# A change to a kernel

A Trainium2 kernel in raw Bass. Each change is traced through the code before it is run; then its result is given, and at the end why.

## The inputs

From the reference program:

~~~python
kernel_name = 'mk_vit_tower_d1_tok_img256_r4_f80869'
~~~

The reference program's inputs, by name, type and shape:

~~~text
x: float32 [16, 1, 224, 224]
L0_tok_W: float32 [64, 64]
L0_tok_b: float32 [64]
L0_attn_W_ih: float32 [64, 64]
L0_attn_W_hh: float32 [64, 64]
L0_attn_b_ih: float32 [64]
L0_attn_b_hh: float32 [64]
L0_ffn_gate_w: float32 [64, 16]
L0_ffn_gate_b: float32 [16]
L0_ffn_w1: float32 [16, 64, 128]
L0_ffn_b1: float32 [16, 128]
L0_ffn_w2: float32 [16, 128, 64]
L0_ffn_b2: float32 [16, 64]
L0_ffn_gamma: float32 [64]
L0_ffn_beta: float32 [64]
~~~

## The kernel

This version passes the check below. Parts that the changes do not touch are left out, as marked.

~~~python
import concourse.bass as bass
from concourse import mybir
from contextlib import ExitStack
def vit_tower_kernel(nc, x_in, tok, cell_w, cell_b, gate_w, gate_b,
                     w1, b1, w2, b2, gamma, beta, out):
    f32 = mybir.dt.float32
    f32r = mybir.dt.float32r
    i32 = mybir.dt.int32
    ALU = mybir.AluOpType
    ACT = mybir.ActivationFunctionType
    X = mybir.AxisListType.X
    D = cell_w.shape[2]
    STEPS = out.shape[0]
    P = out.shape[1]
    TILES = out.shape[2]
    TOK = P * TILES
    HALF = TOK // 2
    E = w1.shape[1]
    Q = E // 2
    F = w1.shape[2]
    K_IN = tok.shape[1] - 1
    PAIRS = (TILES + 1) // 2
    EVEN = 2 * PAIRS
    FIRST = P * PAIRS
    REST = TOK - FIRST
    EPS = 1e-5
    FAR = -1.0e30
    RING = 4
    LANES = 3
    PARTS = 4
    assert 2 * D == 128 and F == 128 and FIRST <= 512 and HALF <= 512 and EVEN * D <= 512
    assert Q % RING == 0 and (STEPS - 4) % 2 == 0
    gates_dram = nc.dram_tensor("gates_dram", (STEPS, E, EVEN * P), f32)
    h2_dram = nc.dram_tensor("h2_dram", (STEPS, P, TILES, D + 1), f32)
    ctx = ExitStack()
    with ctx:
        def sb(name, shape, dt=f32):
            return ctx.enter_context(nc.sbuf_tensor(name, shape, dt))
        def ps(name, banks):
            return ctx.enter_context(nc.psum_tensor(name, [128, 512 * banks], f32))
        def sem(name):
            return ctx.enter_context(nc.semaphore(name))
        tokt = sb("tokt", [D, K_IN + 1])
        tokw = sb("tokw", [K_IN + 1, D + 1])
# ... lines 45 to 52 left out
        b1c = sb("b1c", [F, E])
# ... lines 54 to 62 left out
        fold = sb("fold", [2 * D, D + 1])
        half_fold = sb("half_fold", [2 * D, 2, D + 1])
        cen = sb("cen", [P, TILES, D])
        sq = sb("sq", [P, LANES, TILES, D + 1])
        var = sb("var", [P, LANES, TILES])
        inv_std = sb("inv_std", [P, LANES, TILES])
        xcur = sb("xcur", [K_IN + 1, TOK])
        h1 = [sb(f"h1_{i}", [P, TILES, D + 1]) for i in range(2)]
        xn1 = sb("xn1", [P, TILES, D])
        state = sb("state", [2 * D, 2, FIRST])
# ... lines 73 to 81 left out
        gt = sb("gt", [2 * E, FIRST])
        spread = [sb(f"spread{i}", [2 * D, Q, TOK]) for i in range(2)]
        hexp = [sb(f"hexp{i}", [F, TOK]) for i in range(RING)]
# ... lines 85 to 90 left out
        pZ = [ps(f"pZ{i}", 2) for i in range(2)]
        pO = ps("pO", 2)
        pA = ps("pA", 1)
        pB = ps("pB", 1)
        class Chain:
            def __init__(self, name, stages):
                self.sem, self.stages = sem(name), stages.split()
            def wait(self, eng, step, stage):
                eng.wait_ge(self.sem, step * len(self.stages) + self.stages.index(stage) + 1)
        EMBED = Chain("embed_stage", "h1 kept square var rstd norm turned xn1t_odd xn1t")
        MIX = Chain("mix_stage", "pre hid_odd hid hid_turned h2 square var rstd x2 hi lo "
                                 "turned_a turned_b xt_a xt_b")
        GATE = Chain("gate_stage", "logits hi_part biased max1 hit1 ranked1 first1 best1 without "
                                   "max2 hit2 ranked2 first2 best2 diff exp den p1 p2 g1 g2 gates turned gt")
        CLOSE = Chain("close_stage", "turned center square var rstd norm gamma out")
        def at(t, steady, first=None, fill=None):
            slot = fill if known(t, 0) else first if known(t, 1) else None
            return steady if slot is None else slot
        embed_loaded = sem("embed_weights_loaded")
        cell_loaded = sem("cell_weights_loaded")
        gate_loaded = sem("w1_and_gate_weights_loaded")
        experts_loaded = sem("expert_weights_loaded")
        xload = sem("x_loaded")
        consts = sem("constants_set")
        rb_set = sem("rb_set")
        rank_set = sem("rank_set")
        gw_split = sem("gate_w_split")
        w1_split = sem("w1_split")
        tokw_made = sem("centred_embed_weights")
        h2_stored = sem("h2_stored")
        h2_loaded = sem("h2_loaded")
        h2b_set = sem("h2b_set")
        gt_stored = sem("gates_stored")
        spread_in = [sem(f"spread_loaded_{i}") for i in range(PARTS)]
        z_ready = sem("z_ready")
        h_ready = sem("h_ready")
        y_ready = sem("y_ready")
        p_ready = sem("product_ready")
        summed = sem("product_summed")
        stored = sem("out_stored")
        def halves(tensor):
            return tensor[:, :].rearrange("p (b c) -> p b c", b=2)[:, :, 0:HALF]
        def tiles_of(bank):
            return bank[0:P, 0:TILES * D].rearrange("p (i d) -> p i d", d=D)
        def tiles_and_mean(bank):
            return bank[0:P, 0:TILES * (D + 1)].rearrange("p (i d) -> p i d", d=D + 1)
        def over_d(ap):
            return ap.unsqueeze(2).to_broadcast([P, TILES, D])
        def over_e(ap):
            return ap.unsqueeze(2).to_broadcast([P, TILES, E])
        def over_tiles(ap, n):
            return ap.unsqueeze(1).to_broadcast([P, TILES, n])
        def known(value, bound):
            return isinstance(value, int) and value < bound
        def run(eng, body):
            body(-2, 0, mix=True, embed=True)
            body(-1, 1, gate=True, mix=True, embed=True)
            body(0, 0, experts=True, gate=True, mix=True, embed=True)
            for t in range(1, STEPS - 3, 2):
                body(t, 1, experts=True, gate=True, mix=True, embed=True, close=True)
                body(t + 1, 0, experts=True, gate=True, mix=True, embed=True, close=True)
            body(STEPS - 3, 1, experts=True, gate=True, mix=True, close=True)
            body(STEPS - 2, 0, experts=True, gate=True, close=True)
            body(STEPS - 1, 1, experts=True, close=True)
# ... lines 155 to 161 left out
        CELL_LOADED = 16 * len(cell_loads)
        GATE_LOADED = 16 * len(gate_loads)
        EXPERTS_LOADED = 16 * len(expert_loads)
        fills = [(fold[:, 0:D], -1.0 / D), (fold[:, D:D + 1], 1.0 / D), (xcur[K_IN:K_IN + 1, :], 1.0),
                 (ident[:, :], 0.0), (sq[:, :, :, D:D + 1], EPS), (nhalf[:, :], -0.5), (state[:, :, :], 0.0),
                 (gates[:, :, :], 0.0), (half_fold[:, :, :], 0.0)]
        FOLD_SET, ONES_SET, EPS_SET, STATE_SET = 4, 5, 7, 9
        RANK_SET, IDENT_SET, HALVES_SET = len(fills) + 3, len(fills) + 4, len(fills) + 6
        @block.sync
        def _(sp):
            def load_x(s):
                if not known(s, 1):
                    EMBED.wait(sp, s - 1, "h1")
                sp.dma_start(xcur[0:K_IN, :], x_in[:, bass.ds(s * TOK, TOK)]).then_inc(xload, 16)
            def keep_h2(s):
                MIX.wait(sp, s, "h2")
                sp.dma_start(h2_dram[bass.ds(s, 1), :, :, :].rearrange("s p i d -> (s p) i d"),
                             h2[:, :, :]).then_inc(h2_stored, 16)
            def fetch_h2(s):
                sp.wait_ge(h2_stored, 16 * s + 16)
                sp.dma_start(h2c[:, :, :], h2_dram[bass.ds(s, 1), :, :, :].rearrange("s p i d -> (s p) i d"))\
                    .then_inc(h2_loaded, 16)
            def spread_gates(s, par):
                GATE.wait(sp, s, "gt")
                rows = gates_dram[bass.ds(s, 1), :, :].rearrange("s e (i c) -> (s e) i c", i=PAIRS)
                for k in range(2):
                    n = TILES // 2 + 1 - k
                    sp.dma_start(rows[:, 0:n, k * P:(k + 1) * P],
                                 gt[k * E:(k + 1) * E, 0:n * P].rearrange("e (i p) -> e i p", p=P))\
                        .then_inc(gt_stored, 16)
                sp.wait_ge(gt_stored, 32 * s + 32)
                if not known(s, 2):
                    sp.wait_ge(p_ready, (s - 1) * 2 * Q)
                for part in range(PARTS):
                    for k in range(2):
                        q0, n = part * (Q // PARTS), Q // PARTS
                        src = gates_dram[bass.ds(s, 1), :, 0:TOK].rearrange("s (q k) n -> k s q n", k=2)[k]
                        sp.dma_start(spread[par][k * D:(k + 1) * D, q0:q0 + n, :],
                                     src[:, q0:q0 + n, :].to_broadcast([D, n, TOK])).then_inc(spread_in[part], 16)
            def store(s):
                CLOSE.wait(sp, s, "out")
                sp.dma_start(out[bass.ds(s, 1), :, :, :].rearrange("s p i d -> (s p) i d"), yo[:, :, :])\
                    .then_inc(stored, 16)
            def body(t, par, experts=False, gate=False, mix=False, embed=False, close=False):
                if embed and (known(t, 0) or not known(t, 1)):
                    load_x(t + 3)
                if known(t, -1):
                    for dst, src in expert_loads:
                        sp.dma_start(dst, src).then_inc(experts_loaded, 16)
                if close:
                    fetch_h2(t - 1)
                if mix:
                    keep_h2(t + 2)
                if known(t, 0) and gate:
                    load_x(t + 4)
                if gate:
                    spread_gates(t + 1, 1 - par)
                if close:
                    store(t - 1)
            load_x(0)
            for dst, src in embed_loads:
                sp.dma_start(dst, src).then_inc(embed_loaded, 16)
            for dst, src in cell_loads:
                sp.dma_start(dst, src).then_inc(cell_loaded, 16)
            for dst, src in gate_loads:
                sp.dma_start(dst, src).then_inc(gate_loaded, 16)
            run(sp, body)
            fetch_h2(STEPS - 1)
            store(STEPS - 1)
            sp.wait_ge(stored, 16 * STEPS + 16)
        @block.gpsimd
        def _(pool):
            for k, (dst, value) in enumerate(fills[:2]):
                if k:
                    pool.wait_ge(consts, k)
                nc.gpsimd.memset(dst, value).then_inc(consts, 1)
            for k in range(2):
                pool.wait_ge(consts, 2 + k)
                rows = fold[k * D:(k + 1) * D, 0:D]
                nc.gpsimd.affine_select(out=rows, in_=rows, compare_op=ALU.not_equal, fill=1.0 - 1.0 / D,
                                        base=0, pattern=[[-1, D]], channel_multiplier=1).then_inc(consts, 1)
            for k, (dst, value) in enumerate(fills[2:]):
                pool.wait_ge(consts, FOLD_SET + k)
                nc.gpsimd.memset(dst, value).then_inc(consts, 1)
            pool.wait_ge(consts, RANK_SET - 1)
            nc.gpsimd.iota(rank_i[:, :], pattern=[[-1, E]], base=E, channel_multiplier=0).then_inc(consts, 1)
            pool.wait_ge(consts, RANK_SET)
            nc.gpsimd.affine_select(out=ident[:, :], in_=ident[:, :], compare_op=ALU.not_equal, fill=1.0,
                                    base=0, pattern=[[-1, 128]], channel_multiplier=1).then_inc(consts, 1)
            for k in range(2):
                pool.wait_ge(consts, IDENT_SET + k)
                rows = slice((1 - k) * D, (2 - k) * D)
                nc.gpsimd.tensor_copy(half_fold[rows, k, :], fold[rows, :]).then_inc(consts, 1)
            pool.wait_ge(consts, HALVES_SET)
            nc.gpsimd.memset(yo[:, :, :], 0.0).then_inc(stored, 16)
            def rstd(chain, s, lane):
                chain.wait(pool, s, "var")
                nc.gpsimd.tensor_tensor(inv_std[:, lane, :], var[:, lane, :], nhalf[:, :], ALU.pow)\
                    .then_inc(chain.sem, 1)
            def add_beta(s):
                pool.wait_ge(experts_loaded, EXPERTS_LOADED)
                pool.wait_ge(h2_loaded, 16 * s + 16)
                nc.gpsimd.tensor_tensor(h2b[:, :, :], h2c[:, :, 0:D], over_tiles(bet[:, :], D), ALU.add)\
                    .then_inc(h2b_set, 1)
                pool.wait_ge(h2b_set, 2 * s + 1)
                nc.gpsimd.tensor_tensor(h2b[:, :, :], h2b[:, :, :], h2c[:, :, D:D + 1].to_broadcast([P, TILES, D]),
                                        ALU.add).then_inc(h2b_set, 1)
            def close_out(s):
                CLOSE.wait(pool, s, "norm")
                nc.gpsimd.tensor_tensor(yn[:, :, :], yn[:, :, :], over_tiles(gam[:, :], D), ALU.mult)\
                    .then_inc(CLOSE.sem, 1)
                CLOSE.wait(pool, s, "gamma")
                pool.wait_ge(h2b_set, 2 * s + 2)
                pool.wait_ge(stored, 16 * s + 16)
                nc.gpsimd.tensor_tensor(yo[:, :, :], yn[:, :, :], h2b[:, :, :], ALU.add).then_inc(CLOSE.sem, 1)
            def body(t, par, experts=False, gate=False, mix=False, embed=False, close=False):
                if close:
                    add_beta(t - 1)
                if mix:
                    rstd(MIX, t + 2, 1)
                if close:
                    rstd(CLOSE, t - 1, 2)
                if embed:
                    rstd(EMBED, t + 3, 0)
                if close:
                    close_out(t - 1)
            rstd(EMBED, 0, 0)
            run(pool, body)
            add_beta(STEPS - 1)
            rstd(CLOSE, STEPS - 1, 2)
            close_out(STEPS - 1)
        @block.scalar
        def _(act):
            def keep_h1(s, par):
                EMBED.wait(act, s, "h1")
                if not known(s, 2):
                    MIX.wait(act, s - 2, "h2")
                nc.scalar.activation(h1[par][:, :, :], tiles_and_mean(pB), ACT.Copy).then_inc(EMBED.sem, 1)
            def keep_xt(s, par):
                MIX.wait(act, s, "turned_b")
                if not known(s, 2):
                    act.wait_ge(summed, (s - 2) * Q + 1)
                nc.scalar.activation(xt[par][:, 0:FIRST], pA[:, 0:FIRST], ACT.Copy).then_inc(MIX.sem, 1)
                nc.scalar.activation(xt[par][:, FIRST:TOK], pB[:, 0:REST], ACT.Copy).then_inc(MIX.sem, 1)
            def square(chain, s, stage, lane, centred):
                chain.wait(act, s, stage)
                nc.scalar.activation(sq[:, lane, :, 0:D], centred, ACT.Square, scale=D ** -0.5).then_inc(chain.sem, 1)
            def close_center(s):
                CLOSE.wait(act, s, "turned")
                nc.scalar.activation(cen[:, :, :], tiles_of(pA), ACT.Copy).then_inc(CLOSE.sem, 1)
            def close_norm(s):
                CLOSE.wait(act, s, "rstd")
                for i in range(TILES):
                    last = nc.scalar.activation(yn[:, i, :], cen[:, i, :], ACT.Copy, scale=inv_std[:, 2, i:i + 1])
                last.then_inc(CLOSE.sem, 1)
            def keep_xn1t(s):
                EMBED.wait(act, s, "turned")
                if not known(s, 1):
                    MIX.wait(act, s - 1, "pre")
                if known(s, 1):
                    act.wait_ge(consts, STATE_SET)
                nc.scalar.activation(state[D:2 * D, 1, 0:REST], pA[D:2 * D, 0:REST], ACT.Copy).then_inc(EMBED.sem, 1)
                nc.scalar.activation(state[0:D, 0, :], pA[0:D, 0:FIRST], ACT.Copy).then_inc(EMBED.sem, 1)
            def new_hidden(s):
                MIX.wait(act, s, "pre")
                nc.scalar.activation(state[0:D, 1, 0:REST], pA[0:D, 0:REST], ACT.Tanh, bias=rb[0:D, 0:1])\
                    .then_inc(MIX.sem, 1)
                nc.scalar.activation(state[D:2 * D, 0, :], pA[D:2 * D, 0:FIRST], ACT.Tanh, bias=rb[D:2 * D, 0:1])\
                    .then_inc(MIX.sem, 1)
            def body(t, par, experts=False, gate=False, mix=False, embed=False, close=False):
                for u in range(E):
                    if experts:
                        n = t * E + u
                        act.wait_ge(z_ready, n + 1)
                        if not known(n, RING):
                            act.wait_ge(y_ready, t * E + 2 * (u // 2) - RING + 2)
                        nc.scalar.activation(hexp[u % RING][:, :].rearrange("p (b c) -> p b c", b=2),
                                             halves(pZ[u % 2]), ACT.Relu, bias=b1c[:, u:u + 1])\
                            .then_inc(h_ready, 1)
                    if gate and u == at(t, 1, first=5):
                        keep_xt(t + 1, 1 - par)
                    if gate and known(t, 0) and u == 1:
                        act.wait_ge(experts_loaded, EXPERTS_LOADED)
                    if embed and u == at(t, 5, first=9):
                        keep_h1(t + 3, 1 - par)
                    if mix and u == at(t, 2, first=6):
                        keep_xn1t(t + 2)
                    if mix and u == at(t, 3, first=7):
                        new_hidden(t + 2)
                    if gate and u == at(t, 6, first=10, fill=2):
                        GATE.wait(act, t + 1, "diff")
                        nc.scalar.activation(tv[:, 5, :], tv[:, 4, :], ACT.Exp).then_inc(GATE.sem, 1)
                    if gate and u == at(t, 10, first=13, fill=4):
                        GATE.wait(act, t + 1, "turned")
                        if not known(t, 0):
                            act.wait_ge(gt_stored, 32 * t + 32)
                        nc.scalar.activation(gt[:, :], pB[0:2 * E, 0:FIRST], ACT.Copy).then_inc(GATE.sem, 1)
                    if mix and u == at(t, 7, first=10):
                        square(MIX, t + 2, "h2", 1, h2[:, :, 0:D])
                    if close and u == 8:
                        close_center(t - 1)
                        square(CLOSE, t - 1, "center", 2, cen[:, :, :])
                    if embed and u == at(t, 9, first=11):
                        square(EMBED, t + 3, "kept", 0, h1[1 - par][:, :, 0:D])
                    if close and u == 14:
                        close_norm(t - 1)
                    if mix and u == at(t, 12, first=14):
                        MIX.wait(act, t + 2, "x2")
                        nc.scalar.activation(x2hl[:, :, 0, :], x2[:, :, :], ACT.Copy).then_inc(MIX.sem, 1)
            act.wait_ge(tokw_made, 1)
            nc.scalar.activation(tokw[:, :], pA[0:K_IN + 1, 0:D + 1], ACT.Copy).then_inc(tokw_made, 1)
            keep_h1(0, 0)
            square(EMBED, 0, "kept", 0, h1[0][:, :, 0:D])
            act.wait_ge(gate_loaded, GATE_LOADED)
            nc.scalar.activation(w1hi[:, :, :], w1f[:, :, :], ACT.Copy).then_inc(w1_split, 1)
            nc.scalar.activation(gwhl[:, 0:E], gwf[:, :], ACT.Copy).then_inc(gw_split, 1)
            act.wait_ge(rb_set, 1)
            run(act, body)
            close_center(STEPS - 1)
# ... lines 381 to 383 left out
        def _(dve):
            def norm_var(chain, s, lane):
                chain.wait(dve, s, "square")
                nc.vector.tensor_reduce(var[:, lane, :], sq[:, lane, :, :], X, ALU.add).then_inc(chain.sem, 1)
            def norm_scale(chain, s, lane, dst, centred):
                chain.wait(dve, s, "rstd")
                nc.vector.tensor_tensor(dst, centred, over_d(inv_std[:, lane, :]), ALU.mult)\
                    .then_inc(chain.sem, 1)
            def bias_logits(s):
                GATE.wait(dve, s, "logits")
                parts = pB[0:P, 0:TILES * 2 * E].rearrange("p (i k e) -> p k i e", e=E, k=2)
                nc.vector.tensor_tensor(lg[:, :, :], parts[:, 0, :, :], over_tiles(gbias[:, :], E), ALU.add)\
                    .then_inc(GATE.sem, 1)
                GATE.wait(dve, s, "hi_part")
                nc.vector.tensor_tensor(lg[:, :, :], parts[:, 1, :, :], lg[:, :, :], ALU.add).then_inc(GATE.sem, 1)
# ... lines 399 to 411 left out
            def find_first(s):
                find(s, 0)
                GATE.wait(dve, s, "best1")
                nc.vector.scalar_tensor_tensor(out=lg[:, :, :], in0=best[0][:, :, :], scalar=FAR, in1=lg[:, :, :],
                                               op0=ALU.mult, op1=ALU.add).then_inc(GATE.sem, 1)
            def find_second(s):
                find(s, 1)
                nc.vector.tensor_tensor(tv[:, 4, :], tv[:, 1, :], tv[:, 0, :], ALU.subtract).then_inc(GATE.sem, 1)
            def gate_weights(s):
                GATE.wait(dve, s, "exp")
                nc.vector.tensor_scalar(tv[:, 6, :], tv[:, 5, :], 1.0, None, ALU.add).then_inc(GATE.sem, 1)
                GATE.wait(dve, s, "den")
                nc.vector.reciprocal(tv[:, 7, :], tv[:, 6, :]).then_inc(GATE.sem, 1)
                GATE.wait(dve, s, "p1")
                nc.vector.tensor_tensor(tv[:, 8, :], tv[:, 5, :], tv[:, 7, :], ALU.mult).then_inc(GATE.sem, 1)
                GATE.wait(dve, s, "p2")
                nc.vector.tensor_tensor(best[0][:, :, :], best[0][:, :, :], over_e(tv[:, 7, :]), ALU.mult)\
                    .then_inc(GATE.sem, 1)
                nc.vector.tensor_tensor(best[1][:, :, :], best[1][:, :, :], over_e(tv[:, 8, :]), ALU.mult)\
                    .then_inc(GATE.sem, 1)
                GATE.wait(dve, s, "g2")
                nc.vector.tensor_tensor(gates[:, 0:TILES, :], best[0][:, :, :], best[1][:, :, :], ALU.add)\
                    .then_inc(GATE.sem, 1)
            def product(step, q, par):
                n = step * Q + q
                if q % (Q // PARTS) == 0:
                    dve.wait_ge(spread_in[q // (Q // PARTS)], (step + 1) * 2 * 16)
                if not known(n, RING):
                    dve.wait_ge(summed, n - RING + 1)
                for b in range(2):
                    dve.wait_ge(y_ready, 2 * n + b + 1)
                    nc.vector.scalar_tensor_tensor(
                        out=prod[q % RING][:, b * HALF:(b + 1) * HALF], in0=halves(pO)[:, b, :],
                        scalar=b2c[:, q:q + 1], in1=spread[par][:, q, b * HALF:(b + 1) * HALF],
                        op0=ALU.add, op1=ALU.mult).then_inc(p_ready, 1)
            def add(step, q, par):
                n = step * Q + q
                dve.wait_ge(p_ready, 2 * n + 2)
                if q == 0:
                    MIX.wait(dve, step, "xt_b")
                    sofar = xt[par][:, :].bitcast(f32)
                else:
                    dve.wait_ge(summed, n)
                    sofar = acc[par][:, :]
                nc.vector.tensor_tensor(acc[par][:, :], sofar, prod[q % RING][:, :], ALU.add).then_inc(summed, 1)
            def body(t, par, experts=False, gate=False, mix=False, embed=False, close=False):
                g, s, a, c = t + 1, t + 2, t + 3, t - 1
                for u in range(E):
                    if experts and u % 2 == 1:
                        if u > 1:
                            product(t, u // 2 - 1, par)
                        elif not known(t, 1):
                            product(t - 1, Q - 1, 1 - par)
                        if u > 3:
                            add(t, u // 2 - 2, par)
                        elif not known(t, 1):
                            add(t - 1, Q - 2 + u // 2, 1 - par)
                    if mix and u == at(t, 0, first=4):
                        norm_scale(EMBED, s, 0, xn1[:, :, :], h1[par][:, :, 0:D])
                    if known(t, -1) and u == 1:
                        dve.wait_ge(w1_split, 1)
                        nc.vector.tensor_tensor(w1lo[:, :, :], w1f[:, :, :], w1hi[:, :, :].bitcast(f32), ALU.subtract)\
                            .then_inc(w1_split, 1)
                        dve.wait_ge(gw_split, 1)
                        nc.vector.tensor_tensor(gwhl[:, E:2 * E], gwf[:, :], gwhl[:, 0:E].bitcast(f32), ALU.subtract)\
                            .then_inc(gw_split, 1)
                    if gate and u == at(t, 3, first=7):
                        bias_logits(g)
                        find_first(g)
                    if gate and known(t, 0) and u == 4:
                        find_second(g)
                        gate_weights(g)
                    if mix and u == at(t, 5, first=9):
                        MIX.wait(dve, s, "hid_turned")
                        if not known(s, 1):
                            dve.wait_ge(h2_stored, 16 * s)
                        nc.vector.tensor_tensor(h2[:, :, :], tiles_and_mean(pA), h1[par][:, :, :], ALU.add)\
                            .then_inc(MIX.sem, 1)
                    if gate and not known(t, 0) and u == at(t, 5, first=9):
                        find_second(g)
                    if gate and not known(t, 0) and u == at(t, 7, first=11):
                        gate_weights(g)
                    if mix and u == at(t, 9, first=11):
                        norm_var(MIX, s, 1)
                    if close and u == 10:
                        norm_var(CLOSE, c, 2)
                    if embed and u == at(t, 11, first=12, fill=15):
                        norm_var(EMBED, a, 0)
                    if mix and u == at(t, 12, first=13):
                        norm_scale(MIX, s, 1, x2[:, :, :], h2[:, :, 0:D])
                    if mix and u == at(t, 14, first=15):
                        MIX.wait(dve, s, "hi")
                        nc.vector.tensor_tensor(x2hl[:, :, 1, :], x2[:, :, :], x2hl[:, :, 0, :].bitcast(f32),
                                                ALU.subtract).then_inc(MIX.sem, 1)
            dve.wait_ge(consts, EPS_SET)
            norm_var(EMBED, 0, 0)
            dve.wait_ge(cell_loaded, CELL_LOADED)
# ... lines 509 to 520 left out
        def _(pe):
            pe.wait_ge(embed_loaded, 16 * len(embed_loads))
            pe.wait_ge(consts, FOLD_SET)
            nc.tensor.matmul(pA[0:K_IN + 1, 0:D + 1], tokt[:, :], fold[0:D, :], start=True, stop=True)\
                .then_inc(tokw_made, 1)
            pe.wait_ge(consts, ONES_SET)
            pe.wait_ge(tokw_made, 2)
            def embed_in(s):
                pe.wait_ge(xload, 16 * s + 16)
                if not known(s, 2):
                    GATE.wait(pe, s - 2, "gt" if known(s, 3) else "biased")
                elif not known(s, 1):
                    EMBED.wait(pe, s - 1, "xn1t")
                for i in range(TILES):
                    last = nc.tensor.matmul(tiles_and_mean(pB)[:, i, :], xcur[:, i * P:(i + 1) * P], tokw[:, :],
                                            start=True, stop=True)
                last.then_inc(EMBED.sem, 1)
            def embed_turn(s):
                EMBED.wait(pe, s, "norm")
                if not known(s, 1):
                    MIX.wait(pe, s - 1, "xt_b")
                for i in range(PAIRS):
                    n = min(2, TILES - 2 * i)
                    last = nc.tensor.transpose(pA[0:n * D, i * P:(i + 1) * P],
                                               xn1[:, 2 * i:2 * i + n, :].rearrange("p a d -> p (a d)"),
                                               ident[0:P, 0:P])
                last.then_inc(EMBED.sem, 1)
            def recur(s):
                EMBED.wait(pe, s, "xn1t")
                nc.tensor.matmul(pA[D:2 * D, 0:FIRST], cell[:, 0, :], state[:, 0, :], start=True, stop=True)
                nc.tensor.matmul(pA[0:D, 0:REST], cell[:, 1, :], state[:, 1, 0:REST], start=True, stop=True)\
                    .then_inc(MIX.sem, 1)
            def hidden_turn(s):
                MIX.wait(pe, s, "hid")
                for i in range(TILES):
                    last = nc.tensor.matmul(tiles_and_mean(pA)[:, i, :],
                                            state[:, i % 2, (i // 2) * P:(i // 2 + 1) * P], half_fold[:, i % 2, :],
                                            start=True, stop=True)
                last.then_inc(MIX.sem, 1)
            def x2_turn(s):
                MIX.wait(pe, s, "lo")
                if not known(s, 1):
                    GATE.wait(pe, s - 1, "gt")
                if not known(s, 3):
                    CLOSE.wait(pe, s - 3, "center")
                for bank, first, end in ((pA, 0, PAIRS), (pB, PAIRS, TILES)):
                    for i in range(first, end):
                        last = nc.tensor.transpose(bank[:, (i - first) * P:(i - first + 1) * P],
                                                   x2hl[:, i, :, :].bitcast(f32).rearrange("p a d -> p (a d)"),
                                                   ident[0:P, 0:P])
                    last.then_inc(MIX.sem, 1)
            def logits(s, par):
                MIX.wait(pe, s, "xt_b")
                if known(s, 1):
                    pe.wait_ge(gw_split, 2)
                for i in range(TILES):
                    last = nc.tensor.matmul(pB[0:P, i * 2 * E:(i + 1) * 2 * E], xt[par][:, i * P:(i + 1) * P],
                                            gwhl[:, :], start=True, stop=True)
                last.then_inc(GATE.sem, 1)
            def gates_turn(s, embed):
                GATE.wait(pe, s, "gates")
                if embed:
                    EMBED.wait(pe, s + 2, "kept")
                for i in range(PAIRS):
                    last = nc.tensor.transpose(pB[0:2 * E, i * P:(i + 1) * P],
                                               gates[:, 2 * i:2 * i + 2, :].rearrange("p a e -> p (a e)"),
                                               ident[0:P, 0:P])
                last.then_inc(GATE.sem, 1)
            def first_layer(t, e, par):
                n = t * E + e
                if e == 0:
                    MIX.wait(pe, t, "xt_b")
                if known(n, 1):
                    pe.wait_ge(w1_split, 2)
                if not known(n, 2):
                    pe.wait_ge(h_ready, n - 1)
                for b in range(2):
                    for k, w in enumerate((w1hi, w1lo)):
                        last = nc.tensor.matmul(halves(pZ[e % 2])[:, b, :], w[:, e, :],
                                                xt[par][:, b * HALF:(b + 1) * HALF], start=(k == 0), stop=(k == 1))
                last.then_inc(z_ready, 1)
            def second_layer(t, q):
                n = t * Q + q
                pe.wait_ge(h_ready, 2 * n + 2)
                for b in range(2):
                    if not known(n, 1):
                        pe.wait_ge(p_ready, 2 * n - 1 + b)
                    for k in range(2):
                        e = 2 * q + k
                        last = nc.tensor.matmul(halves(pO)[k * D:(k + 1) * D, b, :], w2s[:, e, :],
                                                hexp[e % RING][:, b * HALF:(b + 1) * HALF], start=True, stop=True)
                    last.then_inc(y_ready, 1)
            def sum_turn(s, par, mix=False):
                pe.wait_ge(summed, s * Q + Q)
                if mix:
                    MIX.wait(pe, s + 3, "h2")
                if not known(s, 1):
                    CLOSE.wait(pe, s - 1, "out")
                for i in range(TILES):
                    last = nc.tensor.matmul(tiles_of(pA)[:, i, :], acc[par][:, i * P:(i + 1) * P], fold[:, 0:D],
                                            start=True, stop=True)
                last.then_inc(CLOSE.sem, 1)
            def body(t, par, experts=False, gate=False, mix=False, embed=False, close=False):
                for u in range(E):
                    if experts:
                        first_layer(t, u, par)
                    if gate and u == at(t, 3, first=7, fill=2):
                        logits(t + 1, 1 - par)
                    if mix and u == at(t, 3, first=7):
                        recur(t + 2)
                    if gate and u == at(t, 10, first=13, fill=4):
                        gates_turn(t + 1, embed and not known(t, 0))
                    if experts and u % 2 == 1:
                        if u > 1:
                            second_layer(t, u // 2 - 1)
                        elif not known(t, 1):
                            second_layer(t - 1, Q - 1)
                    if mix and u == at(t, 5, first=9):
                        hidden_turn(t + 2)
                    if embed and u == at(t, 5, first=9):
                        embed_in(t + 3)
                    if close and u == 7:
                        sum_turn(t - 1, 1 - par, mix)
                    if gate and u == at(t, 1, first=5):
                        x2_turn(t + 1)
                    if mix and u == at(t, 2, first=6):
                        embed_turn(t + 2)
            embed_in(0)
            pe.wait_ge(consts, HALVES_SET)
            pe.wait_ge(cell_loaded, CELL_LOADED)
            run(pe, body)
            second_layer(STEPS - 1, Q - 1)
            sum_turn(STEPS - 1, (STEPS - 1) % 2)
def kernel(**inputs):
# ... lines 655 to 664 left out
    def a(name):
        return np.asarray(inputs["L0_" + name])
# ... lines 667 to 669 left out
    arrays = {
        "x_in": x, "tok": np.concatenate([a("tok_W"), a("tok_b")[:, None]], 1),
        "cell_w": np.stack([np.concatenate([w_ih, w_hh]), np.concatenate([w_hh, w_ih])], 1),
        "cell_b": np.tile(np.stack([a("attn_b_ih"), a("attn_b_hh")], 1), (2, 1)),
        "gate_w": np.tile(a("ffn_gate_w"), (2, 1)), "gate_b": a("ffn_gate_b"),
# ... lines 675 to 679 left out
    args = [nc.dram_tensor(k, v.shape, mb.dt.from_np(v.dtype), kind="ExternalInput").ap() for k, v in arrays.items()]
    out = nc.dram_tensor("out", (steps, p, tiles, d), mb.dt.float32, kind="ExternalOutput").ap()
# ... lines 682 to 685 left out
~~~

## The check

Each version is built for the chip and then run in the instruction-level simulator with its race detector on. The run must end, and the outputs must be finite and agree with the reference within bounds. A version can fail by a data race, a semaphore race, a deadlock, NaN or inf, wrong values, a read of memory that it has not written, or a refusal by the build. The simulator fills memory that was never written with NaN and refuses most reads of bytes that still belong to an earlier tile.

## Change 1, to the kernel above

~~~diff
--- before.py
+++ after.py
@@ -66,7 +66,7 @@
         sq = sb("sq", [P, LANES, TILES, D + 1])
         var = sb("var", [P, LANES, TILES])
         inv_std = sb("inv_std", [P, LANES, TILES])
-        xcur = sb("xcur", [K_IN + 1, TOK])
+        xcur = [sb(f"xcur{i}", [K_IN + 1, TOK]) for i in range(2)]
         h1 = [sb(f"h1_{i}", [P, TILES, D + 1]) for i in range(2)]
         xn1 = sb("xn1", [P, TILES, D])
         state = sb("state", [2 * D, 2, FIRST])
@@ -97,7 +97,7 @@
                 self.sem, self.stages = sem(name), stages.split()
             def wait(self, eng, step, stage):
                 eng.wait_ge(self.sem, step * len(self.stages) + self.stages.index(stage) + 1)
-        EMBED = Chain("embed_stage", "h1 kept square var rstd norm turned xn1t_odd xn1t")
+        EMBED = Chain("embed_stage", "square var rstd norm turned xn1t_odd xn1t")
         MIX = Chain("mix_stage", "pre hid_odd hid hid_turned h2 square var rstd x2 hi lo "
                                  "turned_a turned_b xt_a xt_b")
         GATE = Chain("gate_stage", "logits hi_part biased max1 hit1 ranked1 first1 best1 without "
@@ -110,13 +110,15 @@
         cell_loaded = sem("cell_weights_loaded")
         gate_loaded = sem("w1_and_gate_weights_loaded")
         experts_loaded = sem("expert_weights_loaded")
-        xload = sem("x_loaded")
+        xload = [sem(f"x_loaded_{i}") for i in range(2)]
         consts = sem("constants_set")
         rb_set = sem("rb_set")
         rank_set = sem("rank_set")
         gw_split = sem("gate_w_split")
         w1_split = sem("w1_split")
         tokw_made = sem("centred_embed_weights")
+        h1_made = sem("h1_made")
+        h1_kept = sem("h1_kept")
         h2_stored = sem("h2_stored")
         h2_loaded = sem("h2_loaded")
         h2b_set = sem("h2b_set")
@@ -162,17 +164,18 @@
         CELL_LOADED = 16 * len(cell_loads)
         GATE_LOADED = 16 * len(gate_loads)
         EXPERTS_LOADED = 16 * len(expert_loads)
-        fills = [(fold[:, 0:D], -1.0 / D), (fold[:, D:D + 1], 1.0 / D), (xcur[K_IN:K_IN + 1, :], 1.0),
+        fills = [(fold[:, 0:D], -1.0 / D), (fold[:, D:D + 1], 1.0 / D), (xcur[0][K_IN:K_IN + 1, :], 1.0),
+                 (xcur[1][K_IN:K_IN + 1, :], 1.0),
                  (ident[:, :], 0.0), (sq[:, :, :, D:D + 1], EPS), (nhalf[:, :], -0.5), (state[:, :, :], 0.0),
                  (gates[:, :, :], 0.0), (half_fold[:, :, :], 0.0)]
-        FOLD_SET, ONES_SET, EPS_SET, STATE_SET = 4, 5, 7, 9
+        FOLD_SET, ONES_SET, EPS_SET, STATE_SET = 4, 6, 8, 10
         RANK_SET, IDENT_SET, HALVES_SET = len(fills) + 3, len(fills) + 4, len(fills) + 6
         @block.sync
         def _(sp):
             def load_x(s):
-                if not known(s, 1):
-                    EMBED.wait(sp, s - 1, "h1")
-                sp.dma_start(xcur[0:K_IN, :], x_in[:, bass.ds(s * TOK, TOK)]).then_inc(xload, 16)
+                if not known(s, 2):
+                    sp.wait_ge(h1_made, s - 2 + 1)
+                sp.dma_start(xcur[s % 2][0:K_IN, :], x_in[:, bass.ds(s * TOK, TOK)]).then_inc(xload[s % 2], 16)
             def keep_h2(s):
                 MIX.wait(sp, s, "h2")
                 sp.dma_start(h2_dram[bass.ds(s, 1), :, :, :].rearrange("s p i d -> (s p) i d"),
@@ -203,18 +206,18 @@
                 sp.dma_start(out[bass.ds(s, 1), :, :, :].rearrange("s p i d -> (s p) i d"), yo[:, :, :])\
                     .then_inc(stored, 16)
             def body(t, par, experts=False, gate=False, mix=False, embed=False, close=False):
-                if embed and (known(t, 0) or not known(t, 1)):
-                    load_x(t + 3)
+                if embed and known(t + 4, STEPS):
+                    load_x(t + 4)
                 if known(t, -1):
                     for dst, src in expert_loads:
                         sp.dma_start(dst, src).then_inc(experts_loaded, 16)
                 if close:
                     fetch_h2(t - 1)
+                if gate and known(t, 0):
+                    spread_gates(t + 1, 1 - par)
                 if mix:
                     keep_h2(t + 2)
-                if known(t, 0) and gate:
-                    load_x(t + 4)
-                if gate:
+                if gate and not known(t, 0):
                     spread_gates(t + 1, 1 - par)
                 if close:
                     store(t - 1)
@@ -223,6 +226,7 @@
                 sp.dma_start(dst, src).then_inc(embed_loaded, 16)
             for dst, src in cell_loads:
                 sp.dma_start(dst, src).then_inc(cell_loaded, 16)
+            load_x(1)
             for dst, src in gate_loads:
                 sp.dma_start(dst, src).then_inc(gate_loaded, 16)
             run(sp, body)
@@ -277,11 +281,13 @@
             def body(t, par, experts=False, gate=False, mix=False, embed=False, close=False):
                 if close:
                     add_beta(t - 1)
+                if known(t, 0) and gate:
+                    rstd(EMBED, t + 3, 0)
                 if mix:
                     rstd(MIX, t + 2, 1)
                 if close:
                     rstd(CLOSE, t - 1, 2)
-                if embed:
+                if embed and not (known(t, 0) and gate):
                     rstd(EMBED, t + 3, 0)
                 if close:
                     close_out(t - 1)
@@ -293,10 +299,10 @@
         @block.scalar
         def _(act):
             def keep_h1(s, par):
-                EMBED.wait(act, s, "h1")
+                act.wait_ge(h1_made, s + 1)
                 if not known(s, 2):
                     MIX.wait(act, s - 2, "h2")
-                nc.scalar.activation(h1[par][:, :, :], tiles_and_mean(pB), ACT.Copy).then_inc(EMBED.sem, 1)
+                nc.scalar.activation(h1[par][:, :, :], tiles_and_mean(pB), ACT.Copy).then_inc(h1_kept, 1)
             def keep_xt(s, par):
                 MIX.wait(act, s, "turned_b")
                 if not known(s, 2):
@@ -304,7 +310,12 @@
                 nc.scalar.activation(xt[par][:, 0:FIRST], pA[:, 0:FIRST], ACT.Copy).then_inc(MIX.sem, 1)
                 nc.scalar.activation(xt[par][:, FIRST:TOK], pB[:, 0:REST], ACT.Copy).then_inc(MIX.sem, 1)
             def square(chain, s, stage, lane, centred):
-                chain.wait(act, s, stage)
+                if chain is EMBED:
+                    act.wait_ge(h1_kept, s + 1)
+                    if not known(s, 1):
+                        EMBED.wait(act, s - 1, "xn1t")
+                else:
+                    chain.wait(act, s, stage)
                 nc.scalar.activation(sq[:, lane, :, 0:D], centred, ACT.Square, scale=D ** -0.5).then_inc(chain.sem, 1)
             def close_center(s):
                 CLOSE.wait(act, s, "turned")
@@ -328,44 +339,48 @@
                     .then_inc(MIX.sem, 1)
                 nc.scalar.activation(state[D:2 * D, 0, :], pA[D:2 * D, 0:FIRST], ACT.Tanh, bias=rb[D:2 * D, 0:1])\
                     .then_inc(MIX.sem, 1)
+            def relu(t, u):
+                n = t * E + u
+                act.wait_ge(z_ready, n + 1)
+                if known(n, 1):
+                    act.wait_ge(experts_loaded, EXPERTS_LOADED)
+                if not known(n, RING):
+                    act.wait_ge(y_ready, t * E + 2 * (u // 2) - RING + 2)
+                nc.scalar.activation(hexp[u % RING][:, :].rearrange("p (b c) -> p b c", b=2),
+                                     halves(pZ[u % 2]), ACT.Relu, bias=b1c[:, u:u + 1]).then_inc(h_ready, 1)
             def body(t, par, experts=False, gate=False, mix=False, embed=False, close=False):
                 for u in range(E):
-                    if experts:
-                        n = t * E + u
-                        act.wait_ge(z_ready, n + 1)
-                        if not known(n, RING):
-                            act.wait_ge(y_ready, t * E + 2 * (u // 2) - RING + 2)
-                        nc.scalar.activation(hexp[u % RING][:, :].rearrange("p (b c) -> p b c", b=2),
-                                             halves(pZ[u % 2]), ACT.Relu, bias=b1c[:, u:u + 1])\
-                            .then_inc(h_ready, 1)
-                    if gate and u == at(t, 1, first=5):
+                    if experts and not (known(t, 1) and u < 2):
+                        relu(t, u)
+                    if gate and known(t, 0) and u == 8:
+                        relu(0, 0)
+                        relu(0, 1)
+                    if gate and u == at(t, 1, first=3):
                         keep_xt(t + 1, 1 - par)
-                    if gate and known(t, 0) and u == 1:
-                        act.wait_ge(experts_loaded, EXPERTS_LOADED)
-                    if embed and u == at(t, 5, first=9):
+                    if embed and u == at(t, 7, first=9, fill=2 if gate else 7):
                         keep_h1(t + 3, 1 - par)
-                    if mix and u == at(t, 2, first=6):
+                    if mix and u == at(t, 3, first=5):
                         keep_xn1t(t + 2)
-                    if mix and u == at(t, 3, first=7):
+                    if mix and u == at(t, 5, first=7, fill=6):
                         new_hidden(t + 2)
-                    if gate and u == at(t, 6, first=10, fill=2):
+                    if gate and u == at(t, 6, first=8, fill=5):
                         GATE.wait(act, t + 1, "diff")
                         nc.scalar.activation(tv[:, 5, :], tv[:, 4, :], ACT.Exp).then_inc(GATE.sem, 1)
-                    if gate and u == at(t, 10, first=13, fill=4):
+                    if gate and u == at(t, 10, first=12, fill=6):
                         GATE.wait(act, t + 1, "turned")
                         if not known(t, 0):
                             act.wait_ge(gt_stored, 32 * t + 32)
                         nc.scalar.activation(gt[:, :], pB[0:2 * E, 0:FIRST], ACT.Copy).then_inc(GATE.sem, 1)
-                    if mix and u == at(t, 7, first=10):
+                    if mix and u == at(t, 9, first=11):
                         square(MIX, t + 2, "h2", 1, h2[:, :, 0:D])
-                    if close and u == 8:
+                    if close and u == 10:
                         close_center(t - 1)
                         square(CLOSE, t - 1, "center", 2, cen[:, :, :])
-                    if embed and u == at(t, 9, first=11):
+                    if embed and u == at(t, 11, first=12, fill=4 if gate else None):
                         square(EMBED, t + 3, "kept", 0, h1[1 - par][:, :, 0:D])
-                    if close and u == 14:
+                    if close and u == 15:
                         close_norm(t - 1)
-                    if mix and u == at(t, 12, first=14):
+                    if mix and u == 14:
                         MIX.wait(act, t + 2, "x2")
                         nc.scalar.activation(x2hl[:, :, 0, :], x2[:, :, :], ACT.Copy).then_inc(MIX.sem, 1)
             act.wait_ge(tokw_made, 1)
@@ -466,7 +481,7 @@
                             add(t, u // 2 - 2, par)
                         elif not known(t, 1):
                             add(t - 1, Q - 2 + u // 2, 1 - par)
-                    if mix and u == at(t, 0, first=4):
+                    if mix and u == at(t, 0, first=2):
                         norm_scale(EMBED, s, 0, xn1[:, :, :], h1[par][:, :, 0:D])
                     if known(t, -1) and u == 1:
                         dve.wait_ge(w1_split, 1)
@@ -475,31 +490,31 @@
                         dve.wait_ge(gw_split, 1)
                         nc.vector.tensor_tensor(gwhl[:, E:2 * E], gwf[:, :], gwhl[:, 0:E].bitcast(f32), ALU.subtract)\
                             .then_inc(gw_split, 1)
-                    if gate and u == at(t, 3, first=7):
+                    if gate and u == at(t, 3, first=5):
                         bias_logits(g)
                         find_first(g)
                     if gate and known(t, 0) and u == 4:
                         find_second(g)
                         gate_weights(g)
-                    if mix and u == at(t, 5, first=9):
+                    if mix and u == at(t, 7, first=9):
                         MIX.wait(dve, s, "hid_turned")
                         if not known(s, 1):
                             dve.wait_ge(h2_stored, 16 * s)
                         nc.vector.tensor_tensor(h2[:, :, :], tiles_and_mean(pA), h1[par][:, :, :], ALU.add)\
                             .then_inc(MIX.sem, 1)
-                    if gate and not known(t, 0) and u == at(t, 5, first=9):
+                    if gate and not known(t, 0) and u == at(t, 5, first=7):
                         find_second(g)
-                    if gate and not known(t, 0) and u == at(t, 7, first=11):
+                    if gate and not known(t, 0) and u == at(t, 7, first=9):
                         gate_weights(g)
-                    if mix and u == at(t, 9, first=11):
+                    if mix and u == 11:
                         norm_var(MIX, s, 1)
-                    if close and u == 10:
+                    if close and u == 12:
                         norm_var(CLOSE, c, 2)
-                    if embed and u == at(t, 11, first=12, fill=15):
+                    if embed and u == at(t, 13, fill=6 if gate else 15):
                         norm_var(EMBED, a, 0)
-                    if mix and u == at(t, 12, first=13):
+                    if mix and u == 13:
                         norm_scale(MIX, s, 1, x2[:, :, :], h2[:, :, 0:D])
-                    if mix and u == at(t, 14, first=15):
+                    if mix and u == at(t, 15, fill=14):
                         MIX.wait(dve, s, "hi")
                         nc.vector.tensor_tensor(x2hl[:, :, 1, :], x2[:, :, :], x2hl[:, :, 0, :].bitcast(f32),
                                                 ALU.subtract).then_inc(MIX.sem, 1)
@@ -526,15 +541,15 @@
             pe.wait_ge(consts, ONES_SET)
             pe.wait_ge(tokw_made, 2)
             def embed_in(s):
-                pe.wait_ge(xload, 16 * s + 16)
+                pe.wait_ge(xload[s % 2], 16 * (s // 2) + 16)
                 if not known(s, 2):
-                    GATE.wait(pe, s - 2, "gt" if known(s, 3) else "biased")
+                    GATE.wait(pe, s - 2, "biased")
                 elif not known(s, 1):
                     EMBED.wait(pe, s - 1, "xn1t")
                 for i in range(TILES):
-                    last = nc.tensor.matmul(tiles_and_mean(pB)[:, i, :], xcur[:, i * P:(i + 1) * P], tokw[:, :],
+                    last = nc.tensor.matmul(tiles_and_mean(pB)[:, i, :], xcur[s % 2][:, i * P:(i + 1) * P], tokw[:, :],
                                             start=True, stop=True)
-                last.then_inc(EMBED.sem, 1)
+                last.then_inc(h1_made, 1)
             def embed_turn(s):
                 EMBED.wait(pe, s, "norm")
                 if not known(s, 1):
@@ -580,7 +595,7 @@
             def gates_turn(s, embed):
                 GATE.wait(pe, s, "gates")
                 if embed:
-                    EMBED.wait(pe, s + 2, "kept")
+                    pe.wait_ge(h1_kept, s + 2 + 1)
                 for i in range(PAIRS):
                     last = nc.tensor.transpose(pB[0:2 * E, i * P:(i + 1) * P],
                                                gates[:, 2 * i:2 * i + 2, :].rearrange("p a e -> p (a e)"),
@@ -622,29 +637,35 @@
                 last.then_inc(CLOSE.sem, 1)
             def body(t, par, experts=False, gate=False, mix=False, embed=False, close=False):
                 for u in range(E):
-                    if experts:
+                    if experts and not (known(t, 1) and u < 2):
                         first_layer(t, u, par)
-                    if gate and u == at(t, 3, first=7, fill=2):
+                    if gate and known(t, 0) and u == 3:
                         logits(t + 1, 1 - par)
-                    if mix and u == at(t, 3, first=7):
+                        embed_in(t + 3)
+                    if mix and u == at(t, 3, first=5):
+                        embed_turn(t + 2)
+                    if gate and not known(t, 0) and u == at(t, 3, first=5):
+                        logits(t + 1, 1 - par)
+                    if mix and u == at(t, 5, first=7):
                         recur(t + 2)
-                    if gate and u == at(t, 10, first=13, fill=4):
-                        gates_turn(t + 1, embed and not known(t, 0))
+                    if gate and u == at(t, 10, first=12, fill=5):
+                        gates_turn(t + 1, embed)
+                    if gate and known(t, 0) and u == 6:
+                        first_layer(0, 0, 1 - par)
+                        first_layer(0, 1, 1 - par)
                     if experts and u % 2 == 1:
                         if u > 1:
                             second_layer(t, u // 2 - 1)
                         elif not known(t, 1):
                             second_layer(t - 1, Q - 1)
-                    if mix and u == at(t, 5, first=9):
+                    if mix and u == at(t, 7, first=9):
                         hidden_turn(t + 2)
-                    if embed and u == at(t, 5, first=9):
+                    if embed and u == at(t, 7, first=9) and not (known(t, 0) and gate):
                         embed_in(t + 3)
-                    if close and u == 7:
+                    if close and u == 9:
                         sum_turn(t - 1, 1 - par, mix)
-                    if gate and u == at(t, 1, first=5):
+                    if gate and u == at(t, 1, first=3):
                         x2_turn(t + 1)
-                    if mix and u == at(t, 2, first=6):
-                        embed_turn(t + 2)
             embed_in(0)
             pe.wait_ge(consts, HALVES_SET)
             pe.wait_ge(cell_loaded, CELL_LOADED)
~~~

### Trace

1. Hunks in order.
- `xcur` becomes two buffers; the embed chain drops "h1 kept" (7 stages remain); `xload` becomes two semaphores; `h1_made` and `h1_kept` are new.
- `fills` gains the ones row of `xcur[1]`; ONES, EPS and STATE become 6, 8, 10.
- Sync: `load_x` alternates slots and waits on `h1_made`; loads move one step earlier; body -1 runs `spread_gates(0)` before `keep_h2(1)`.
- Pool: body -1 does the EMBED rstd first.
- Scalar: `keep_h1` and `square` use the new counters; `relu` is factored out, with relu(0,0) and relu(0,1) moved into body -1; slots shift.
- Vector: slots shift.
- Tensor: `embed_in` uses slot `s % 2` and always waits "biased"; `embed_in(2)` moves before `gates_turn(0)`; first_layer(0,0) and (0,1) move to body -1; `embed_turn` moves to just before `logits`. PSUM: pA, pB, pZ.

2. Constants. Two memsets and two selects give 4. Then xcur0 5, xcur1 6, ident 7, sq 8, nhalf 9, state 10, gates 11, half_fold 12. `len(fills)` is 10, so RANK_SET is 13: the pool waits 12 and iota makes 13; ident makes 14; the half copies make 16, which is HALVES_SET. All constants agree. PE waits 6 before any embed, so both ones rows are set.

3. Can an x load overwrite data in use, or can a count be met early? Loads 0 and 1 are issued before `run`; body t issues t+4, so -2 gives 2, -1 gives 3, 0 gives 4, and STEPS-4 would give STEPS, which `known(t + 4, STEPS)` refuses. Load 2 waits `h1_made` 1, after embed_in(0) has read slot 0. Load 3 waits 2. `xload[0]` is awaited at 16 for s=0 and 32 for s=2. The second load on a semaphore starts only after a matmul that itself waited for the first, so the Trainium skill's warning about two DMAs in flight sharing one semaphore does not bite. Closed.

4. Is the shortened EMBED chain still serial? Its increments are square (ACT), var (DVE), rstd (Pool), norm (DVE), turned (PE) and two xn1t copies (ACT): seven, matching the names. `EMBED.wait(act, s - 1, "xn1t")` holds square(s) until step s-1 has all seven. For s=2 that is value 14, then square makes 15. This also protects sq lane 0, inv_std lane 0 and xn1. `h1_made` is incremented only by PE and `h1_kept` only by ACT. No printed wait names the removed stages; the string "kept" passed to `square` is not looked up for EMBED. Lines 381-383 and 509-520 are left out.

5. Body -2. PE: embed_turn(0) at u=3, recur(0) at 5, hidden_turn(0) and embed_in(1) at 7. ACT: keep_xn1t(0) 3, new_hidden(0) 6, keep_h1(1) 7, square MIX 9, square EMBED(1) 11, hi 14. DVE: norm 0, h2 7, var 11, x2 13, lo 14, EMBED var 15. Each producer precedes its consumer; load 2 needs only `h1_made` 1. No cycle.

6. Could x2_turn(0) in body -1 overwrite pB before keep_h1(1) has read it? It waits only "lo". lo waits hi; ACT issued hi at u=14 after square EMBED(1), which had waited `h1_kept` 2. The same holds at t=0 (12 then 14), steady (11 then 14) and t=-1 (4 then 14). Closed by `act.wait_ge(h1_kept, s + 1)`.

7. Body -1 on pB. u=1: x2_turn(0); ACT keep_xt(0) gives xt_b. u=3: logits(0), then embed_in(2), which waits biased(0), made at DVE u=3 after both reads of the logits. keep_h1(2), ACT u=2, reads pB; gates_turn(0) at PE u=5 waits `h1_kept` 3, then turns pB over to the gt copy at ACT u=6. The next writer, x2_turn(1), waits gt(0). Each pB reader is closed before the next writer.

8. Does body -1 block? PE u=3 goes on to embed_turn(1), needing norm(1) from DVE u=0 and xt_b(0). ACT u=3 keep_xn1t(1), u=4 square EMBED(2), u=5 Exp after diff (DVE u=4). PE u=5 recur(1) gives "pre", then gates_turn waits gates, made by DVE after Exp. ACT u=6 new_hidden(1), then gt. DVE u=6 takes EMBED var(2), u=7 h2(1), so the pool's order EMBED then MIX matches. Sync's spread_gates(0) waits gt(0), which does not need h2 store 1; h2(1) needs only store 0, already issued. h2(2) comes later and needs 32. No cycle.

9. Early experts. PE u=6 runs first_layer(0,0), (0,1) into pZ0 and pZ1, with `1 - par` = 0, after xt_b(0) and w1_split 2. ACT u=8 relu(0,0) waits experts_loaded; relu(0,1) follows. Body 0 skips u<2 on both engines, so z_ready and h_ready keep numbering 1, 2, 3. The removed early experts wait on ACT is replaced inside `relu`; w2s and b2c readers follow through h_ready and y_ready. Closed.

10. Body 0. PE u=3: second_layer(0,0), then x2_turn(1). ACT u=3 keep_xt(1). PE u=5: embed_turn(2), logits(1), second_layer(0,1), which needs p_ready 1 and 2 from product(0,0) at DVE u=3. relu(0,4) needs y_ready 2, relu(0,6) needs 4; both are supplied before PE waits on them. recur(2) at 7; hidden_turn(2) and embed_in(3) at 9, with xload[1] at 32 from load 3. DVE u=9 h2(2), then gate_weights after Exp at ACT u=8. gates_turn(1) at 12 follows keep_h1(3) at 9.

11. Middle body, t=1. Does the later h2 leave pA in conflict? x2_turn(2) u=1, keep_xt u=1, embed_turn(3) u=3 after xt_b(2), keep_xn1t u=3, recur 5, new_hidden 5, hidden_turn 7, h2 7, sum_turn(0) 9 after `MIX.wait(pe, s + 3, "h2")`, close_center 10. Every pA writer waits for the former reader. The next x2_turn overwriting a sum waits "center", once s reaches 3. DVE vars at 11, 12, 13 match the pool's MIX, CLOSE, EMBED order, and their squares sit at ACT 9, 10, 11. x2 13, hi 14, lo 15, close_norm 15: forward only.

12. xt and h1 reuse. keep_xt(2) rewrites xt[0]; turned_b(2) comes from PE after all step 0 first layers and `summed` is at least 1. The h1 slot waits h2(s-2). Both are safe.

13. Last bodies. STEPS-3 has no embed, so gates_turn omits its h1 wait and no pB copy is pending. STEPS-2 has no mix; its sum_turn is issued after logits, hence after xt_b. STEPS-1 only runs experts and close. Nothing awaits a load that is not issued. The extra buffer is one row of TOK floats, and HALF <= 512 caps it at 4 KiB.

14. No fault remains on the printed lines. The riskiest access is embed_in(2) writing pB between logits(0) and gates_turn(0): `GATE.wait(pe, s - 2, "biased")` guards its start, and `pe.wait_ge(h1_kept, s + 2 + 1)` protects its result. The forecast is a pass, with residual risk in the left-out lines.

Verdict before the run: it passes the check (chance of passing: 90 in 100).

### Result

The version passed the check.

## Why change 1 passed

A near version failed with a semaphore race:

~~~text
SemaphoreRace: PE (I-4074) waits for semaphore $108 x_loaded >= 48, which can be met by SP (I-62) (incremented it to 48) and also by SP (I-71) (incremented it to 64): on hardware the wait may pass after either.
~~~

From that version to this one (the hunks that bear on the fault; 6 others are left out):

~~~diff
--- before.py
+++ after.py
@@ -111,5 +111,5 @@
         gate_loaded = sem("w1_and_gate_weights_loaded")
         experts_loaded = sem("expert_weights_loaded")
-        xload = sem("x_loaded")
+        xload = [sem(f"x_loaded_{i}") for i in range(2)]
         consts = sem("constants_set")
         rb_set = sem("rb_set")
@@ -173,6 +175,6 @@
             def load_x(s):
                 if not known(s, 2):
-                    EMBED.wait(sp, s - 2, "h1")
-                sp.dma_start(xcur[s % 2][0:K_IN, :], x_in[:, bass.ds(s * TOK, TOK)]).then_inc(xload, 16)
+                    sp.wait_ge(h1_made, s - 2 + 1)
+                sp.dma_start(xcur[s % 2][0:K_IN, :], x_in[:, bass.ds(s * TOK, TOK)]).then_inc(xload[s % 2], 16)
             def keep_h2(s):
                 MIX.wait(sp, s, "h2")
@@ -535,5 +542,5 @@
             pe.wait_ge(tokw_made, 2)
             def embed_in(s):
-                pe.wait_ge(xload, 16 * s + 16)
+                pe.wait_ge(xload[s % 2], 16 * (s // 2) + 16)
                 if not known(s, 2):
                     GATE.wait(pe, s - 2, "biased")
@@ -543,5 +550,5 @@
                     last = nc.tensor.matmul(tiles_and_mean(pB)[:, i, :], xcur[s % 2][:, i * P:(i + 1) * P], tokw[:, :],
                                             start=True, stop=True)
-                last.then_inc(EMBED.sem, 1)
+                last.then_inc(h1_made, 1)
             def embed_turn(s):
                 EMBED.wait(pe, s, "norm")
~~~

The easiest place to break was the x prefetch. With two `xcur` slots, load s waits only for the embed matmuls of step s-2, so loads s-1 and s can be in flight together. In the near version both incremented one `xload`, and `pe.wait_ge(xload, 16 * s + 16)` for s=2 waits for 48. The message says that wait can be met by SP (I-62), which took the count to 48, and by SP (I-71), which took it to 64. Each load adds 16, so these are the third and fourth loads, loads 2 and 3. The rule comes from the message and from the Trainium skill's DMA page: when two DMAs in flight share a semaphore and a wait counts only the earlier one, the later one's early engine completions can fill the count.

The passing version has `.then_inc(xload[s % 2], 16)` and `pe.wait_ge(xload[s % 2], 16 * (s // 2) + 16)`. Load 2 now counts slot 0 from 16 to 32, load 3 counts slot 1 from 16 to 32. The next load on slot 0, load 4, waits `sp.wait_ge(h1_made, s - 2 + 1)`, that is 3, which embed_in(2) supplies only after its own wait for 32. So each semaphore has one load in flight.

The separate `h1_made` and `h1_kept` let embed_in(s) run ahead of the rest of the EMBED chain; that the single chain would have failed there is not shown by any run.

On a chip. No chip run of this version is shown, and a pass in the simulator leaves that open.

The trace in hindsight. The forecast was right. Step 3 decided it: it named the shared-semaphore hazard and the per-slot wait that removes it, with counts 16 and 32 that hold. Step 4 covers the split chain: seven stages, value 14 before square(2), both correct.

Step 13 is false in "one row of TOK floats, and HALF <= 512 caps it at 4 KiB": the added buffer is `[K_IN + 1, TOK]`, so K_IN + 1 rows; TOK floats is its size per partition, at most 4 KiB there. Step 1 is too broad in two places: `embed_in` waits for "biased" only from s=2 on (s=1 waits for "xn1t"), and in body -1 `embed_turn(1)` comes after `logits(0)`, as step 8 has it.

The result settles that the build found space and that the deadlock walks of steps 5, 8, 10 and 11 hold in the simulator. Lines 381 to 383 and 509 to 520 stayed unseen; step 4 said so.

To carry over. When a prefetch gains a second buffer and a later load can be in flight beside the one that a wait counts, check that its DMA semaphore is split per slot too, and that the next load on a slot waits for the consumer that awaited the previous one.
